# Limit on outstanding indirect DMAs on the Pool queue, in the sorted-row scatter and the output scatter

A Trainium2 kernel in raw Bass, reviewed for correctness before it was run.

## The reference

~~~python
import numpy as np
import jax
import jax.numpy as jnp
def _softmax(x, axis=-1):
    return jax.nn.softmax(x, axis=axis)
def _gelu(x):
    return jax.nn.gelu(x, approximate=True)
def _silu(x):
    return jax.nn.silu(x)
def _sigmoid(x):
    return jax.nn.sigmoid(x)
def _layernorm(x, axis=-1, eps=1e-05):
    m = jnp.mean(x, axis=axis, keepdims=True)
    v = jnp.var(x, axis=axis, keepdims=True)
    return (x - m) / jnp.sqrt(v + eps)
def _scatter_add(tgt, idx, src, axis=0):
    return tgt.at[idx].add(src)
def _segment_sum(src, seg, n):
    return jax.ops.segment_sum(src, seg, n)
kernel_name = 'mk_seq_postln_d1_jaxref_r8_bbe017'
def setup_inputs(seed: int=0):
    np.random.seed(seed)
    _w = jnp.asarray
    def _L0_attn_setup():
        import jax, jax.numpy as jnp
        import numpy as np
        B, L, D_IN, D_OUT, H = (4, 256, 128, 128, 16)
        DH = D_OUT // H
        EPS = 1e-06
        def _rmsnorm(x, w):
            var = jnp.mean(jnp.square(x), axis=-1, keepdims=True)
            return x * jax.lax.rsqrt(var + EPS) * w
        key = jax.random.key(seed)
        ks = jax.random.split(key, 12)
        s_in = 1.0 / np.sqrt(D_IN)
        s_out = 1.0 / np.sqrt(D_OUT)
        return {'x': jax.random.normal(ks[0], (B, L, D_IN), jnp.float32), 'Wq': jax.random.normal(ks[1], (D_OUT, D_IN), jnp.float32) * s_in, 'Wk': jax.random.normal(ks[2], (D_OUT, D_IN), jnp.float32) * s_in, 'Wv': jax.random.normal(ks[3], (D_OUT, D_IN), jnp.float32) * s_in, 'Wg': jax.random.normal(ks[4], (D_OUT, D_IN), jnp.float32) * s_in, 'Wb': jax.random.normal(ks[5], (D_OUT, D_IN), jnp.float32) * s_in, 'Wa': jax.random.normal(ks[6], (H, D_IN), jnp.float32) * s_in, 'dt_bias': jnp.ones((H,), jnp.float32), 'A_log': jnp.log(jax.random.uniform(ks[7], (H,), jnp.float32, 0.001, 16.0)), 'norm_w': jnp.ones((DH,), jnp.float32), 'Wo': jax.random.normal(ks[8], (D_OUT, D_OUT), jnp.float32) * s_out, 'bo': jnp.zeros((D_OUT,), jnp.float32)}
    _L0_attn_in = _L0_attn_setup()
    def _L0_ffn_setup():
        import jax, jax.numpy as jnp
        import numpy as np
        S, B, H, I, E = (64, 2, 128, 352, 8)
        key = jax.random.key(seed)
        ks = jax.random.split(key, 5)
        return {'hidden_states': jax.random.normal(ks[0], (S, B, H), dtype=jnp.float32), 'router_w': jax.random.normal(ks[1], (E, H), dtype=jnp.float32) * 0.02, 'gate_w': jax.random.normal(ks[2], (E, I, H), dtype=jnp.float32) * 0.02, 'up_w': jax.random.normal(ks[3], (E, I, H), dtype=jnp.float32) * 0.02, 'down_w': jax.random.normal(ks[4], (E, H, I), dtype=jnp.float32) * 0.02}
    _L0_ffn_in = _L0_ffn_setup()
    _d = {'L0_attn_x': _L0_attn_in['x'], 'L0_attn_Wq': _L0_attn_in['Wq'], 'L0_attn_Wk': _L0_attn_in['Wk'], 'L0_attn_Wv': _L0_attn_in['Wv'], 'L0_attn_Wg': _L0_attn_in['Wg'], 'L0_attn_Wb': _L0_attn_in['Wb'], 'L0_attn_Wa': _L0_attn_in['Wa'], 'L0_attn_dt_bias': _L0_attn_in['dt_bias'], 'L0_attn_A_log': _L0_attn_in['A_log'], 'L0_attn_norm_w': _L0_attn_in['norm_w'], 'L0_attn_Wo': _L0_attn_in['Wo'], 'L0_attn_bo': _L0_attn_in['bo'], 'L0_ffn_router_w': _L0_ffn_in['router_w'], 'L0_ffn_gate_w': _L0_ffn_in['gate_w'], 'L0_ffn_up_w': _L0_ffn_in['up_w'], 'L0_ffn_down_w': _L0_ffn_in['down_w']}
    _x0 = _d['L0_attn_x']
    _d['L0_attn_x'] = jax.random.normal(jax.random.fold_in(jax.random.key(seed), 1), (16, 512, 128), dtype=_x0.dtype)
    del _x0
    return _d
def reference(L0_attn_x, L0_attn_Wq, L0_attn_Wk, L0_attn_Wv, L0_attn_Wg, L0_attn_Wb, L0_attn_Wa, L0_attn_dt_bias, L0_attn_A_log, L0_attn_norm_w, L0_attn_Wo, L0_attn_bo, L0_ffn_router_w, L0_ffn_gate_w, L0_ffn_up_w, L0_ffn_down_w):
    def _L0_attn_ref(x, Wq, Wk, Wv, Wg, Wb, Wa, dt_bias, A_log, norm_w, Wo, bo):
        import jax, jax.numpy as jnp
        import numpy as np
        B, L, D_IN, D_OUT, H = (4, 256, 128, 128, 16)
        DH = D_OUT // H
        EPS = 1e-06
        def _rmsnorm(x, w):
            var = jnp.mean(jnp.square(x), axis=-1, keepdims=True)
            return x * jax.lax.rsqrt(var + EPS) * w
        b, l, _ = x.shape
        q = (x @ Wq.T).reshape(b, l, H, DH)
        k = (x @ Wk.T).reshape(b, l, H, DH)
        v = (x @ Wv.T).reshape(b, l, H, DH)
        gate = (x @ Wg.T).reshape(b, l, H, DH)
        beta = jax.nn.sigmoid(x @ Wb.T).reshape(b, l, H, DH)
        alpha = jnp.exp(-jnp.exp(A_log)[None, None, :] * jax.nn.softplus(x @ Wa.T + dt_bias))
        q = q / jnp.linalg.norm(q, axis=-1, keepdims=True) / np.sqrt(DH)
        k = k / jnp.linalg.norm(k, axis=-1, keepdims=True)
        def step(S, inp):
            k_t, q_t, v_t, beta_t, a_t = inp
            S = S * a_t[..., None, None]
            kv_mem = jnp.einsum('bhd,bhde->bhe', k_t, S)
            delta = (v_t - kv_mem) * beta_t
            S = S + k_t[..., :, None] * delta[..., None, :]
            y_t = jnp.einsum('bhd,bhde->bhe', q_t, S)
            return (S, y_t)
        tfirst = lambda a: jnp.moveaxis(a, 1, 0)
        S0 = jnp.zeros((b, H, DH, DH), x.dtype)
        _, ys = jax.lax.scan(step, S0, (tfirst(k), tfirst(q), tfirst(v), tfirst(beta), tfirst(alpha)))
        ys = jnp.moveaxis(ys, 0, 1)
        ctx = _rmsnorm(ys, norm_w) * jax.nn.silu(gate)
        ctx = ctx.reshape(b, l, D_OUT)
        return ctx @ Wo.T + bo
    def _L0_ffn_ref(hidden_states, router_w, gate_w, up_w, down_w):
        import jax, jax.numpy as jnp
        import numpy as np
        S, B, H, I, E = (64, 2, 128, 352, 8)
        router_logits = jnp.einsum('sbh,eh->sbe', hidden_states, router_w)
        routing_indices = jnp.argmax(router_logits, axis=-1)
        out = jnp.zeros_like(hidden_states)
        for e in range(E):
            mask = (routing_indices == e)[..., None]
            xe = jnp.where(mask, hidden_states, 0.0)
            g = jnp.einsum('sbh,ih->sbi', xe, gate_w[e])
            u = jnp.einsum('sbh,ih->sbi', xe, up_w[e])
            ye = jnp.einsum('sbi,hi->sbh', jax.nn.silu(g) * u, down_w[e])
            out = out + jnp.where(mask, ye, 0.0)
        return out
    x = L0_attn_x
    x = _layernorm(x + _L0_attn_ref(x, L0_attn_Wq, L0_attn_Wk, L0_attn_Wv, L0_attn_Wg, L0_attn_Wb, L0_attn_Wa, L0_attn_dt_bias, L0_attn_A_log, L0_attn_norm_w, L0_attn_Wo, L0_attn_bo), axis=-1)
    x = _layernorm(x + _L0_ffn_ref(x, L0_ffn_router_w, L0_ffn_gate_w, L0_ffn_up_w, L0_ffn_down_w), axis=-1)
    return x
_drawn_inputs = setup_inputs
def setup_inputs(seed=0):
    import zlib
    import numpy as np
    out = dict(_drawn_inputs(seed))
    spreads = {'L0_attn_dt_bias': (1.0, 0.6), 'L0_attn_norm_w': (1.0, 0.2), 'L0_attn_bo': (0.0, 0.1)}
    factors = {'L0_ffn_router_w': 6.232,
     'L0_ffn_gate_w': 5.903,
     'L0_ffn_up_w': 5.862,
     'L0_ffn_down_w': 5.863}
    for name, (base, spread) in spreads.items():
        noise = np.random.default_rng([zlib.crc32(name.encode()), seed]).standard_normal(out[name].shape)
        drawn = base * np.exp(spread * noise) if base else spread * noise
        out[name] = jnp.asarray(drawn.astype(out[name].dtype))
    for name, factor in factors.items():
        out[name] = (out[name] * factor).astype(out[name].dtype)
    return out
~~~

## The kernel before

This version passed the check below.

Parts that the change does not touch are left out, as marked.

~~~python
from contextlib import ExitStack
import concourse.bass as bass
from concourse import mybir
F32 = mybir.dt.float32
I32 = mybir.dt.int32
ALU = mybir.AluOpType
ACT = mybir.ActivationFunctionType
AX = mybir.AxisListType.X
P = 128
NB, L, D = 16, 512, 128
H, DH = 16, 8
T, C = 32, 4
NW, NCH = L // T, T // C
WN = NB * T
NN = NB * NCH
TW = WN // P
NT = NW * TW
E, I = 8, 352
IC = (I + P - 1) // P
MT = NT + E
REGION = NT * P + P
NF = NT + E - 1
WA = 7
TA = -(-(WA * TW * P - E * (P - 1)) // P)
LN_EPS, RMS_EPS = 1e-5, 1e-6
HV = NB // 2
CB = 4 * WN
# ... lines 28 to 30 left out
def block_kernel(nc, t):
    ctx = ExitStack()
    with ctx:
        def sb(name, shape, dt=F32):
            return ctx.enter_context(nc.sbuf_tensor(name, shape, dt))
        def sem(name):
            return ctx.enter_context(nc.semaphore(name))
# ... lines 38 to 77 left out
        def sa(name, shape):
            return att.enter_context(nc.sbuf_tensor(name, shape, F32))
# ... lines 80 to 94 left out
        z_relu, z_log = sa("z_relu", [P, 2 * T]), sa("z_log", [P, 2 * T])
        v_h = [sa(f"v_h{n}", [P, DH * 2 * C, NCH]) for n in range(3)]
        decays = two_a("decays", [P, 2, 9, NCH])
        k_gam = two_a("k_gam", [P, NCH, 2, C, DH])
        k_end = two_a("k_end", [P, NCH, 2, DH, C])
        solve = two_a("solve", [P, NCH, DH * 2, C, C])
        kkd = sa("kkd", [P, 96])
        prod = sa("prod", [P, 4, DH * 2 * C, DH + 1])
        mix = sa("mix", [P, DH * 2, C, C])
        upd = sa("upd", [P, DH * 2 * DH, C + 1])
        x_res = sa("x_res", [P, WN])
        gate = [sa(f"gate{n}", [P, WN]) for n in range(5)]
        q_gam = two_a("q_gam", [P, NCH, DH, 2, C])
        q_norm = [sa(f"q_norm{n}", [P, 2 * T]) for n in range(3)]
        qkd = two_a("qkd", [P, 160])
        s_keep = [sa(f"s_keep{n}", [P, DH, DH * 2]) for n in range(4)]
        d_keep = two_a("d_keep", [P, DH * 2, C, NCH])
        q_prod = two_a("q_prod", [P, 4, DH, DH * 2 * C])
        y_prod = sa("y_prod", [P, 10 * DH * 2 * NCH])
        y_sq = sa("y_sq", [P, DH, 2 * T])
        y_rms = sa("y_rms", [P, 2 * T])
        y_n = sa("y_n", [P, DH, 2 * T])
        y_ch = sa("y_ch", [P, WN])
        ctx_t = sa("ctx_t", [P, WN])
        post_sq = sa("post_sq", [P, TW, D])
        x1_ct = sa("x1_ct", [P, TW, P])
        psum = ctx.enter_context(nc.psum_tensor("banks", [P, 8, WN], F32))
        pb = [psum[:, n, :] for n in range(8)]
        chain_ps, y_ps, post_ps = pb[0:2], pb[2:4], pb[4]
        pre_ps = psum[:, 5:8, :]
        d_last = pre_ps[:, 0, :].rearrange("p (n j c) -> p n j c", j=C, c=NCH)
        s_const, s_setup, s_neg_a = sem("s_const"), sem("s_setup"), sem("s_neg_a")
        s_wk, s_early, s_zero, s_head = sem("s_wk"), sem("s_early"), sem("s_zero"), sem("s_head")
        s_xct = [sem(f"s_xct{n}") for n in range(2)]
        s_xres, s_fold = sem("s_xres"), sem("s_fold")
        s_kst, s_qst, s_vst, s_bst, s_zst, s_yst = (sem(f"s_{n}st") for n in "kqvbzy")
        s_kld, s_qld, s_vld, s_bld, s_zld, s_yld = (sem(f"s_{n}ld") for n in "kqvbzy")
        act, dve, pool, pe = (Steps(sem(f"s_{n}")) for n in ("act", "dve", "pool", "pe"))
        att.close()
        gate_up_we = sb("gate_up_we", [P, E, 2, I])
        down_we = sb("down_we", [P, IC, E, D])
        NR, NX, NV, NG, NH, NO = 32, 4, 24, 6, 3, 12
        PE_TAIL, ACT_TAIL, DVE_TAIL = 7, 6, 8
        w_tile = [sb(f"w_tile{n}", [P, I + IC * P]) for n in range(NG)]
        xs_t = [sb(f"xs_t{n}", [P, P]) for n in range(NX)]
        silu = two("silu", [P, IC * P])
        hid = [sb(f"hid{n}", [P, IC * P]) for n in range(NH)]
        res2_sq = two("res2_sq", [P, D + 1])
        var2, rstd2 = sb("var2", [P, NF]), sb("rstd2", [P, NF])
        xs = [sb(f"xs{n}", [P, D + 1]) for n in range(TA)]
        res2 = [sb(f"res2_{n}", [P, D + 1]) for n in range(TA)]
        xs += [sb(f"xs{n}", [P, D + 1]) for n in range(TA, NR)]
        res2 += [sb(f"res2_{n}", [P, D + 1]) for n in range(TA, NV)]
        rows_out = [sb(f"rows_out{n}", [P, D]) for n in range(NO)]
        side = pre_ps[:, 2, :]
        tail_cand, tail_before = (side[:, n:n + TW * E].rearrange("p (t e) -> p t e", e=E) for n in (2 * P, 2 * P + TW * E))
        tail_top, tail_place = side[:, 3 * P:3 * P + TW], side[:, 3 * P + TW:3 * P + 2 * TW]
        down_mean = side[:, 3 * P + 2 * TW:3 * P + 2 * TW + IC * E]
        cand, before = (chain_ps[n][:, 2 * P:2 * P + TW * E].rearrange("p (t e) -> p t e", e=E) for n in range(2))
        top, place_f = (chain_ps[n][:, 3 * P:3 * P + TW] for n in range(2))
        s_iota, s_wexp = sem("s_iota"), sem("s_wexp")
        s_table_a, s_table_b, s_fill, s_pad = sem("s_table_a"), sem("s_table_b"), sem("s_fill"), sem("s_pad")
        s_sorted_a, s_sorted = sem("s_sorted_a"), sem("s_sorted")
        s_xs, s_scat = [sem(f"s_xs{n}") for n in range(NR)], [sem(f"s_scat{n}") for n in range(NO)]
        s_w = [sem(f"s_w{n}") for n in range(NG)]
        s_wpad, s_wmean, s_wdown = sem("s_wpad"), sem("s_wmean"), sem("s_wdown")
        s_xturn, s_xt, s_gate, s_up, s_silu, s_hid, s_down, s_sum, s_var, s_rstd, s_norm = (
            sem(f"s_{n}") for n in ("xturn", "xt", "gate", "up", "silu", "hid", "down", "sum", "var2", "rstd2", "norm"))
        s_log, s_rstd_last = sem("s_log2"), sem("s_rstd_last")
        down_ps = pb[1:3]
        def turn_ps(tile):
            return pb[0] if tile < TA or tile % 2 == 0 else pb[7]
        def g_ps(tile):
            return pb[5] if tile < TA or tile % 2 == 0 else pb[3]
        def u_ps(tile):
            return pb[6] if tile < TA or tile % 2 == 0 else pb[4]
        def same_bank(tile):
            return tile - 1 if tile < TA else tile - 2
        def zv_ps(win):
            return post_ps if win == 2 else pre_ps[:, 2, :]
        def count_of(r):
            bank = post_ps if r < NW - 4 else pre_ps[:, 1, :] if r == NW - 4 else side
            return bank[:, 0:(TW + 1) * E]
        def end_of(r):
            return end_at[2] if r == WA else end_at[r % 2]
        n_table_a, n_steps_a, n_table_b = 14, 16, 18
        def table_a(eng, k):
            v = nc.vector
            at = 64
            counts, shifted, whole, ends = (side[0:1, at + n * E:at + (n + 1) * E] for n in range(4))
            past = side[0:1, at + 4 * E:at + 4 * E + TA * E].rearrange("p (s e) -> p s e", e=E)
            row, expert_ps = (side[0:1, at + 4 * E + TA * (E + n):at + 4 * E + TA * (E + n + 1)] for n in range(2))
            over_s = lambda x: x.unsqueeze(1).to_broadcast([1, TA, E])
            steps = iota_t[:, 0:TA].unsqueeze(2).to_broadcast([1, TA, E])
            if k:
                eng.wait_ge(s_table_a, k)
            else:
                eng.wait_ge(s_iota, 16)
            if k == 0:
                ins = v.tensor_copy(counts, end_of(WA)[0:1, :])
            if k == 1:
                ins = v.tensor_tensor(tiles_i[:, :], counts, region_at[0:1, :], ALU.subtract)
            if k == 2:
                ins = v.tensor_scalar(shifted.bitcast(I32), tiles_i[:, :], P.bit_length() - 1, None, ALU.logical_shift_right)
            if k == 3:
                ins = v.tensor_copy(whole, shifted.bitcast(I32))
            if k == 4:
                ins = v.tensor_tensor_scan(ends, ones[0:1, 0:E], whole, 0.0, ALU.mult, ALU.add)
            if k == 5:
                ins = v.tensor_tensor(past, over_s(ends), steps, ALU.is_le)
            if k == 6:
                ins = v.tensor_reduce(expert_f[:, 0:TA], past, AX, ALU.add)
            if k == 7:
                ins = v.tensor_reduce(expert_ps, past, AX, ALU.add)
            if k == 8:
                ins = v.tensor_scalar(coef[:, :], whole, -float(P), float(REGION), ALU.mult, ALU.add)
            if k == 9:
                ins = v.tensor_tensor(past, past, over_s(coef[:, :]), ALU.mult)
            if k == 10:
                ins = v.tensor_reduce(row, past, AX, ALU.add)
            if k == 11:
                ins = v.scalar_tensor_tensor(row, iota_t[:, 0:TA], float(P), row, ALU.mult, ALU.add)
            if k == 12:
                ins = v.scalar_tensor_tensor(row_expert[0][:, 0:TA], row, float(E), expert_f[:, 0:TA], ALU.mult, ALU.add)
            if k == 13:
                ins = v.tensor_copy(expert_at[0][:, 0:TA], expert_ps)
            if k == 14:
                ins = v.tensor_scalar(capped[:, 1:E + 1], ends, float(TA), None, ALU.min)
            if k == 15:
                ins = v.tensor_tensor(done_a[:, 0:E], capped[:, 1:E + 1], capped[:, 0:E], ALU.subtract)
            ins.then_inc(s_table_a, 1)
        def table_b(eng, first, last):
            v, SB = nc.vector, NF - TA
            past = side[0:1, 0:SB * E].rearrange("p (s e) -> p s e", e=E)
            row = side[0:1, SB * E:SB * E + SB]
            counts, shifted, whole = (side[0:1, SB * E + SB + n * E:SB * E + SB + (n + 1) * E] for n in range(3))
            over_s = lambda x: x.unsqueeze(1).to_broadcast([1, SB, E])
            for k in range(first, last):
                if k:
                    eng.wait_ge(s_table_b, k)
                if k == 0:
                    ins = v.tensor_copy(counts, end_of(NW)[0:1, :])
                if k == 1:
                    ins = v.tensor_copy(fill_at[:, :], counts)
                if k == 2:
                    ins = v.scalar_tensor_tensor(tiles_i[:, :], counts, float(P - 1), region_at[0:1, :], ALU.add, ALU.subtract)
                if k == 3:
                    ins = v.tensor_scalar(shifted.bitcast(I32), tiles_i[:, :], P.bit_length() - 1, None,
                                          ALU.logical_shift_right)
                if k == 4:
                    ins = v.tensor_copy(whole, shifted.bitcast(I32))
                if k == 5:
                    ins = v.tensor_tensor(whole, whole, done_a[:, 0:E], ALU.subtract)
                if k == 6:
                    ins = v.tensor_tensor_scan(counts, ones[0:1, 0:E], whole, 0.0, ALU.mult, ALU.add)
                if k == 7:
                    ins = v.tensor_tensor(past, over_s(counts), iota_t[:, 0:SB].unsqueeze(2).to_broadcast([1, SB, E]), ALU.is_le)
                if k == 8:
                    ins = v.tensor_reduce(expert_f[:, :], past[:, :, 0:E - 1], AX, ALU.add)
                if k == 9:
                    ins = v.tensor_copy(expert_at[1][:, :], expert_f[:, :])
                if k == 10:
                    ins = v.tensor_scalar(shifted, whole, -float(P), float(REGION), ALU.mult, ALU.add)
                if k == 11:
                    ins = v.scalar_tensor_tensor(shifted, done_a[:, 1:E + 1], float(P), shifted, ALU.mult, ALU.add)
                if k == 12:
                    ins = v.scalar_tensor_tensor(coef[:, :], done_a[:, 0:E], -float(P), shifted, ALU.mult, ALU.add)
                if k == 13:
                    ins = v.tensor_tensor(past, past, over_s(coef[:, :]), ALU.mult)
                if k == 14:
                    ins = v.tensor_reduce(row, past, AX, ALU.add)
                if k == 15:
                    ins = v.scalar_tensor_tensor(row, iota_t[:, 0:SB], float(P), row, ALU.mult, ALU.add)
                if k == 16:
                    ins = v.scalar_tensor_tensor(row, done_a[:, 0:1].to_broadcast([1, SB]), float(P), row, ALU.mult, ALU.add)
                if k == 17:
                    ins = v.scalar_tensor_tensor(row_expert[1][:, :], row, float(E), expert_f[:, :], ALU.mult, ALU.add)
                ins.then_inc(s_table_b, 1)
        def to_sorted(eng, t0, t1):
            for m in range(t0, t1):
                eng.indirect_dma_start(t["x_sorted"], bass.IndirectOffsetOnAxis(ap=place[:, m:m + 1], axis=0),
                                       x1_all[:, m, :], None).then_inc(s_sorted_a if m < WA * TW else s_sorted, 16)
        def after(eng, s, tile):
            if tile >= 0:
                eng.wait_ge(s, tile + 1)
        def after_scatter(eng, tile):
            if tile >= 0:
                eng.wait_ge(s_scat[tile % NO], 16 * (tile // NO + 1))
        def slot(tile):
            return (0, tile) if tile < TA else (1, tile - TA)
        place_of = {}
        def row_and_expert(eng, tile):
            if tile not in place_of:
                part, at = slot(tile)
                last = min(at + 4, (TA, NF - TA)[part])
                if part == 1 and at == 0:
                    eng.wait_ge(s_table_b, n_table_b)
                _, loaded = nc.values_load_multi_w_load_instructions(
                    row_expert[part][0:1, at:last], engines=[mybir.EngineType.SP], min_val=0,
                    max_val=(E * REGION + (E - 2) * P) * E + E - 1)
                place_of.update(zip(range(tile, tile + last - at), loaded))
            return place_of[tile]
        def load_weights(eng, tile):
            at = (row_and_expert(eng, tile) & (E - 1)) * (2 * I)
            after(eng, s_up, tile - NG)
            eng.dma_start(w_tile[tile % NG][:, 0:2 * I],
                          gate_up_we[:, :, :, :].rearrange("p e g i -> p (e g i)")[:, bass.ds(at, 2 * I)]) \
                .then_inc(s_w[tile % NG], 16)
        def load_rows(eng, tile):
            row = row_and_expert(eng, tile) >> (E.bit_length() - 1)
            after_scatter(eng, tile - NR)
            eng.dma_start(xs[tile % NR][:, :], t["x_sorted"][bass.ds(row, P), :]).then_inc(s_xs[tile % NR], 16)
        def fill_regions(eng):
            eng.wait_ge(s_table_b, 2)
            for half in range(2):
                _, starts = nc.values_load_multi_w_load_instructions(
                    fill_at[0:1, half * E // 2:(half + 1) * E // 2], engines=[mybir.EngineType.SP], min_val=0,
                    max_val=E * REGION - P)
                for row in starts:
                    eng.dma_start(t["x_sorted"][bass.ds(row, P), :], no_token[:, :]).then_inc(s_pad, 16)
        def finish_sync(eng):
            for tile in range(TA, TA + 4):
                load_weights(eng, tile)
            eng.wait_ge(s_sorted, 16 * (NT - WA * TW))
            eng.wait_ge(s_pad, 16 * (1 + E))
            for tile in range(TA, TA + NG):
                load_rows(eng, tile)
            load_weights(eng, TA + NG - 2)
            for tile in range(TA, NF):
                if tile + NG < NF:
                    load_rows(eng, tile + NG)
                if tile + NG - 1 < NF:
                    load_weights(eng, tile + NG - 1)
            for n in range(NO):
                eng.wait_ge(s_scat[n], 16 * len(range(n, NF, NO)))
        def expert_pe(eng, step):
            mm, tr = nc.tensor.matmul, nc.tensor.transpose
            tile = step + 3
            if tile < NF:
                eng.wait_ge(s_xs[tile % NR], 16 * (tile // NR + 1))
                after(eng, s_xt, same_bank(tile))
                tr(turn_ps(tile)[:, 0:P], xs[tile % NR][:, 0:D], ident[:, :]).then_inc(s_xturn, 1)
            tile = step + 2
            if 0 <= tile < NF:
                after(eng, s_xt, tile)
                eng.wait_ge(s_w[tile % NG], 16 * (tile // NG + 1))
                for g, ps, done, free in ((0, g_ps, s_gate, s_silu), (1, u_ps, s_up, s_hid)):
                    after(eng, free, same_bank(tile))
                    for c in range(IC):
                        last = mm(ps(tile)[:, c * P:(c + 1) * P],
                                  w_tile[tile % NG][:, g * I + c * P:g * I + (c + 1) * P],
                                  xs_t[tile % NX][:, :], start=True, stop=True)
                    last.then_inc(done, 1)
            tile = step
            if 0 <= tile:
                part, n = slot(tile)
                at = eng.value_load(expert_at[part][0:1, n:n + 1], min_val=0, max_val=E - 1) * P
                if tile == 0:
                    eng.wait_ge(s_wmean, 3)
                after(eng, s_hid, tile)
                after(eng, s_sum, tile - 2)
                for c in range(IC):
                    last = mm(down_ps[tile % 2][:, 0:D], hid[tile % NH][:, c * P:(c + 1) * P],
                              down_we[:, c, :, :].rearrange("p e d -> p (e d)")[:, bass.ds(at, D)],
                              start=(c == 0), stop=(c == IC - 1))
                last.then_inc(s_down, 1)
        def finish_pe(eng):
            for step in range(PE_TAIL, NF):
                expert_pe(eng, step)
        def expert_act(eng, step):
            A = nc.scalar.activation
            tile = step + 3
            if tile < NF:
                after(eng, s_xturn, tile)
                after(eng, s_up, tile - NX)
                A(xs_t[tile % NX][:, :], turn_ps(tile)[:, 0:P], ACT.Copy).then_inc(s_xt, 1)
            def squares():
                tile = step - 1
                if 0 <= tile < NF:
                    after(eng, s_sum, tile)
                    after(eng, s_var, tile - 2)
                    A(res2_sq[tile % 2][:, :], res2[tile % NV][:, :], ACT.Square, scale=D ** -0.5,
                      accum_out=var2[:, tile:tile + 1]).then_inc(s_var, 1)
            if step >= TA:
                squares()
            tile = step + 2
            if 0 <= tile < NF:
                after(eng, s_gate, tile)
                after(eng, s_hid, tile - 2)
                A(silu[tile % 2][:, :], g_ps(tile)[:, 0:IC * P], ACT.Silu).then_inc(s_silu, 1)
            if step < TA:
                squares()
        roots = [0, TA - 4, TA + 6, TA + 14, TA + 21, TA + 27] + list(range(TA + 31, NF - 3, 3))
        ROOTS_POOL = len(roots) - 1
        roots += [NF - 2, NF - 1, NF]
        NORM = TA + 1
        root_of = {tile: n for n in range(len(roots) - 1) for tile in range(roots[n], roots[n + 1])}
        def normed(step):
            if step < NORM:
                return 0
            done = max(n for n in range(len(roots)) if roots[n] <= (step if n > ROOTS_POOL else step - 2))
            return min(roots[done], 8 + (7 * (step - NORM) + 2) // 5)
        def finish_act(eng):
            def norm(tile):
                if tile < roots[ROOTS_POOL]:
                    after(eng, s_rstd, root_of[tile])
                else:
                    after(eng, s_rstd_last, root_of[tile] - ROOTS_POOL)
                after_scatter(eng, tile - NO)
                nc.scalar.activation(rows_out[tile % NO][:, :], res2[tile % NV][:, 0:D], ACT.Copy,
                                     scale=rstd2[:, tile:tile + 1]).then_inc(s_norm, 1)
            def last_root(n):
                first, last = roots[n], roots[n + 1]
                after(eng, s_var, last - 1)
                nc.scalar.activation(rstd2[:, first:last], var2[:, first:last], ACT.Ln).then_inc(s_log, 1)
                after(eng, s_log, n - ROOTS_POOL)
                nc.scalar.activation(rstd2[:, first:last], rstd2[:, first:last], ACT.Exp, scale=-0.5).then_inc(s_rstd_last, 1)
            for step in range(ACT_TAIL, NF + 1):
                if step == NORM:
                    for tile in range(normed(step)):
                        norm(tile)
                expert_act(eng, step)
                if step == NF - 3:
                    nc.scalar.preload_act_table_set("natural_log_exp_and_others")
                for n in range(ROOTS_POOL, len(roots) - 1):
                    if step == roots[n + 1]:
                        last_root(n)
                if step > NORM:
                    for tile in range(normed(step - 1), normed(step)):
                        norm(tile)
            assert normed(NF) == NF
        def finish_pool(eng):
            past_end = eng.to_reg(NT * P - 1)
            def scatter(tile):
                after(eng, s_norm, tile)
                eng.indirect_dma_start(t["out"],
                                       bass.IndirectOffsetOnAxis(ap=xs[tile % NR][:, D:D + 1].bitcast(I32), axis=0),
                                       rows_out[tile % NO][:, :], None, bounds_check=past_end, oob_is_err=False) \
                    .then_inc(s_scat[tile % NO], 16)
            sent = 0
            for n in range(ROOTS_POOL):
                a, b = roots[n], roots[n + 1]
                after(eng, s_var, b - 1)
                nc.gpsimd.tensor_tensor(rstd2[:, a:b], var2[:, a:b], minus_half[:, :].to_broadcast([P, b - a]), ALU.pow) \
                    .then_inc(s_rstd, 1)
                until = b - 3 if n > 5 else b - 5
                for tile in range(sent, until):
                    scatter(tile)
                sent = max(sent, until)
            for tile in range(sent, NF):
                scatter(tile)
        def expert_dve(eng, step):
            v = nc.vector
            tile = step - 1
            if 0 <= tile < NF:
                after(eng, s_down, tile)
                after(eng, s_norm, tile - NV)
                v.tensor_tensor(res2[tile % NV][:, 0:D], down_ps[tile % 2][:, 0:D], xs[tile % NR][:, 0:D], ALU.add) \
                    .then_inc(s_sum, 1)
            tile = step + 2
            if 0 <= tile < NF:
                after(eng, s_silu, tile)
                after(eng, s_up, tile)
                after(eng, s_down, tile - NH)
                v.tensor_tensor(hid[tile % NH][:, :], u_ps(tile)[:, 0:IC * P], silu[tile % 2][:, :], ALU.mult) \
                    .then_inc(s_hid, 1)
        def finish_dve(eng):
            v = nc.vector
            for n in range(TA, NV):
                v.memset(res2[n][:, D:D + 1], (LN_EPS * D) ** 0.5)
            for n, step in enumerate(range(DVE_TAIL, NF + 1)):
                expert_dve(eng, step)
                if n < 4:
                    table_b(eng, (7, 9, 13, 15)[n], (9, 13, 15, n_table_b)[n])
        def pads(eng):
            v = nc.vector
            for n in range(NG):
                v.memset(w_tile[n][:, 2 * I:I + IC * P], 0.0).then_inc(s_wpad, 1)
            for n in range(TA):
                v.memset(res2[n][:, D:D + 1], (LN_EPS * D) ** 0.5)
        w_down = down_we[:, :, :, :].rearrange("p c e d -> p (c e) d")
        def down_means(eng):
            v = nc.vector
            eng.wait_ge(s_wdown, 16)
            v.tensor_reduce(down_mean, w_down, AX, ALU.add).then_inc(s_wmean, 1)
            eng.wait_ge(s_wmean, 1)
            v.tensor_scalar(down_mean, down_mean, 1.0 / D, None, ALU.mult).then_inc(s_wmean, 1)
        def centre_down(eng):
            v = nc.vector
            eng.wait_ge(s_wmean, 2)
            v.tensor_tensor(w_down, w_down, down_mean.unsqueeze(2).to_broadcast([P, IC * E, D]), ALU.subtract) \
                .then_inc(s_wmean, 1)
        block = ctx.enter_context(nc.Block())
        def by_slot(tile):
            return tile.rearrange("p (b j c) -> p b c j", b=NB, j=C)
        def spread(flat):
            return flat.rearrange("(b m n) -> m b n", b=NB // 2, m=P)
        def packed(flat):
            return flat.rearrange("(m n) -> m n", m=P)
        v_dram, b_dram, y_dram, z_dram = (t["out"][(NW - 1 - k) * WN:(NW - k) * WN, :].rearrange("m d -> (m d)")
                                          for k in range(4))
        z_dram = z_dram[0:P * 2 * T]
        k_dram, q_dram = ([t[f"{m}_dram"][n].rearrange("p n -> (p n)") for n in range(2)] for m in "kq")
        s_prod, s_read, s_mix, s_delta, s_upd, s_state = (
            sem(f"s_{n}") for n in ("k_prod", "k_sum", "mix", "delta", "upd", "state"))
        SORTED = {w: max(w - 4, 0) for w in range(-2, NW - 2)}
        SORTED.update({NW - 2: 10, NW - 1: 13})
        CNT_LAST = 4 * TW
        class Body:
            def __init__(self, steps, eng, win, dry):
                self.steps, self.eng, self.dry = steps, eng, dry
                self.win, self.ahead, self.near, self.prv, self.old = win, win + 2, win + 1, win - 1, win - 2
                self.load, self.pre = 0 <= win + 2 < NW, 0 <= win + 1 < NW
                self.route = 0 <= win - 3 < NW - 3
                self.chain, self.post, self.out = 0 <= win < NW, 0 <= win - 1 < NW, 0 <= win - 2 < NW - 3
                self.last, self.tail, self.start = win == NW - 1, win == NW, win == -1
            def step(self, label, win, ins):
                if self.dry:
                    self.steps.at[label, win] = len(self.steps.at) + 1
                else:
                    ins().then_inc(self.steps.sem, 1)
            def wait(self, steps, label, win):
                if not self.dry and (label, win) in steps.at:
                    self.eng.wait_ge(steps.sem, steps.at[label, win])
            def wait_dma(self, s, n):
                if not self.dry and n > 0:
                    self.eng.wait_ge(s, 16 * n)
            def wait_chunks(self, s, n):
                if not self.dry and n > 0:
                    self.eng.wait_ge(s, n)
        def pe_body(b):
            w, a, n, p, o = b.win, b.ahead, b.near, b.prv, b.old
            mm, tr = nc.tensor.matmul, nc.tensor.transpose
            def project(label, m, bank, win=a):
                x = x_ct[win % 2][:, :].rearrange("p (b c j) -> p b c j", b=NB, j=C)
                b.step(label, win, lambda: mm(by_slot(bank), w_proj[:, m, :], x, start=True, stop=True))
            def project_heads(label, bank, win=a):
                out = bank[0:H, :].rearrange("p (b j c) -> p b c j", b=NB, j=C)
                x = x_ct[win % 2][:, :].rearrange("p (b c j) -> p b c j", b=NB, j=C)
                b.step(label, win, lambda: mm(out, w_a[:, :], x, start=True, stop=True))
            def k_norms(bank, win):
                b.step("nk", win, lambda: mm(bank, heads[:, :], k_sq[:, :], start=True, stop=True))
            def lag_sums(label, win, out, first, last):
                def go():
                    for d in range(DH):
                        i = mm(out[:, first:last], ident[:, :], kkqk[:, d, first:last], start=(d == 0), stop=(d == DH - 1))
                    if win == 0 and first:
                        for d in range(DH):
                            i = mm(out[:, last:last + 64], ident[:, :], y_sq[:, d, :], start=(d == 0), stop=(d == DH - 1))
                    return i
                b.step(label, win, go)
            def start_up():
                k_at, q_at, z_at, v_at, b_at, g_at = pb[5], pb[6], pb[7], post_ps, y_ps[0], y_ps[1]
                if not b.dry:
                    b.eng.wait_ge(s_zero, 2)
                    for _ in range(3):
                        mm(chain_ps[1][:, 0:2 * P], no_token[:, 0:P], ctx_t[:, 0:2 * P], start=True, stop=True)
                    b.eng.wait_ge(s_wk, 16)
                b.wait_dma(s_xct[0], 1)
                project("k", 1, k_at, 0)
                if not b.dry:
                    b.eng.wait_ge(s_early, n_early)
                project_heads("z", z_at, 0)
                b.wait(act, "k_sq", 0)
                k_norms(chain_ps[1], 0)
                project("q", 0, q_at, 0)
                project("b", 4, b_at, 0)
                project("g", 3, g_at, 0)
                project("v", 2, v_at, 0)
                b.wait_dma(s_xct[1], 1)
                b.wait(dve, "k_n", 0)
                project("k", 1, k_at, 1)
                b.wait(act, "tanh", 0)
                project("b", 4, b_at, 1)
                b.wait(act, "silu", 0)
                project("g", 3, g_at, 1)
                b.wait(act, "z_s", 0)
                project_heads("z", z_at, 1)
                b.wait(act, "kq_s", 0)
                project("q", 0, q_at, 1)
                b.wait(dve, "v_s", 0)
                project("v", 2, v_at, 1)
                b.wait(act, "k_ln", 0)
                b.wait(act, "k_sq", 1)
                k_norms(chain_ps[1], 1)
                if not b.dry:
                    b.eng.wait_ge(s_const, n_const)
                b.wait(dve, "kk3", 0)
                lag_sums("kk", 0, chain_ps[0][:, 256:512], 0, 96)
            def y_chunks(win, m):
                out = y_ps[win % 2].rearrange("p (n c) -> p c n", c=NCH)[:, 4 * m:4 * m + 4, :]
                def go():
                    for d in range(DH):
                        i = mm(out, ident[:, :], q_prod[m][:, :, d, :], start=(m == 0 and d == 0),
                               stop=(d == DH - 1), skip_group_check=True)
                    return i
                b.step(f"y{m}", win, go)
            def y_deltas(label="y"):
                y = y_ps[p % 2].rearrange("p (n m) -> p n m", m=C * NCH)
                def go():
                    at = 0
                    for d in range(C):
                        size = (C - d) * NCH
                        i = mm(y[:, :, d * NCH:], ident[:, :], y_prod[:, at:at + DH * 2 * size], start=False, stop=True,
                               skip_group_check=True)
                        at += DH * 2 * size
                    return i
                b.step(label, p, go)
            def post_of(win):
                return pre_ps[:, 1, :] if win == NW - 2 else post_ps
            def residual(win):
                bank = post_of(win)
                def go():
                    mm(bank, ident[:, :], bias_o[:, :].unsqueeze(1).to_broadcast([P, TW, D]),
                       start=True, stop=False, skip_group_check=True)
                    for i in range(TW):
# ... lines 611 to 812 left out
        def act_body(b):
            w, a, n, p, o = b.win, b.ahead, b.near, b.prv, b.old
            A = nc.scalar.activation
# ... lines 816 to 1616 left out
        def sp_body(b):
# ... lines 1618 to 1716 left out
            if b.tail:
# ... lines 1718 to 1720 left out
                for tile in range(3):
                    load_weights(e, tile)
                e.wait_ge(s_sorted_a, 16 * WA * TW)
                for tile in range(5):
                    load_rows(e, tile)
# ... lines 1726 to 1849 left out
def kernel(**inputs):
# ... lines 1851 to 1861 left out
    arrays = {
# ... lines 1863 to 1873 left out
        "iota_e": _np.tile(_np.arange(E, dtype=f), (P, 1)), "iota_t": _np.arange(MT, dtype=f)[None, :],
# ... lines 1875 to 1878 left out
    dram = {k: nc.dram_tensor(f"in_{k}", v.shape, _mybir.dt.from_np(v.dtype), kind="ExternalInput").ap()
# ... lines 1880 to 1884 left out
    dram["k_dram"] = [nc.dram_tensor(f"k_dram{n}", (P, WN), F32, kind="Internal").ap() for n in range(2)]
    dram["q_dram"] = [nc.dram_tensor(f"q_dram{n}", (P, WN), F32, kind="Internal").ap() for n in range(2)]
    dram["x_sorted"] = nc.dram_tensor("x_sorted", (E * (REGION + P), D + 1), F32, kind="Internal").ap()
    dram["out"] = nc.dram_tensor("out_0", (NT * P, D), F32, kind="ExternalOutput").ap()
# ... lines 1889 to 1893 left out
~~~

## The change

The kernel scatters normalised tokens into `x_sorted` and finished rows into `out` with indirect DMAs issued from GpSimd. The change keeps at most about two of these in flight, so that the Pool queue's descriptor space is not filled by a long burst. `to_sorted` waits on the running counts of `s_sorted_a` and `s_sorted` before it issues tile `m`. `scatter` waits for the output scatter of two tiles earlier.

~~~diff
--- before.py
+++ after.py
@@ -271,8 +271,12 @@
                     ins = v.scalar_tensor_tensor(row_expert[1][:, :], row, float(E), expert_f[:, :], ALU.mult, ALU.add)
                 ins.then_inc(s_table_b, 1)
         def to_sorted(eng, t0, t1):
             for m in range(t0, t1):
+                if m >= WA * TW + 2:
+                    eng.wait_ge(s_sorted, 16 * (m - 1 - WA * TW))
+                elif 2 <= m < WA * TW:
+                    eng.wait_ge(s_sorted_a, 16 * (m - 1))
                 eng.indirect_dma_start(t["x_sorted"], bass.IndirectOffsetOnAxis(ap=place[:, m:m + 1], axis=0),
                                        x1_all[:, m, :], None).then_inc(s_sorted_a if m < WA * TW else s_sorted, 16)
         def after(eng, s, tile):
             if tile >= 0:
@@ -426,8 +430,9 @@
         def finish_pool(eng):
             past_end = eng.to_reg(NT * P - 1)
             def scatter(tile):
                 after(eng, s_norm, tile)
+                after_scatter(eng, tile - 2)
                 eng.indirect_dma_start(t["out"],
                                        bass.IndirectOffsetOnAxis(ap=xs[tile % NR][:, D:D + 1].bitcast(I32), axis=0),
                                        rows_out[tile % NO][:, :], None, bounds_check=past_end, oob_is_err=False) \
                     .then_inc(s_scat[tile % NO], 16)
~~~

## The check

The check is the build for the chip, then a run in the instruction-level simulator with its race detector on. The run must end, and the outputs must be finite and agree with the reference within bounds. The ways it can end:

A. it passes
B. a data race: two accesses to the same memory (SBUF, PSUM or DRAM) that nothing orders, a PSUM bank conflict among them
C. a semaphore race: a wait that different increments can meet, or an increment or clear that is not ordered with a wait and can change what the wait sees
D. deadlock or hang: instructions wait on each other for ever, whether the build finds the cycle, the simulator stops, or the run times out
E. NaN or inf turns up in an output or on the way
F. wrong values: finite, but they differ from the reference by more than the check allows
G. a read of memory that was never written or still holds another tile's data, or an access out of bounds
H. the build refuses the kernel: no space, an operand or instruction that the hardware rules do not allow, or a check of the builder such as low-precision accumulation
I. the chip stops the program with an error

## The review, before the run

The arithmetic, addresses and shapes are untouched. The risk is in the added waits: whether they can be met, and by which increments.

**Output scatter.** `after_scatter(eng, tile - 2)` waits for `s_scat[(tile - 2) % 12] >= 16 * ((tile - 2) // 12 + 1)`.
- The next increment of that semaphore comes from scatter `tile + 10`, which the same engine issues later. Only scatter `tile - 2` can be in flight on it, so one increment meets the wait.
- Scatter `tile - 2` was issued earlier on Pool, and its completion needs nothing that Pool does afterwards. No cycle arises with `s_norm`, `s_rstd` or ACT's `after_scatter(eng, tile - NO)`. Safe.

**Sorted scatter, counts.** `WA * TW` is 28 and `NT` is 64.
- For `2 <= m < 28` the wait is `16 * (m - 1)` on `s_sorted_a`. By then DMAs 0..m-1 have been issued, which is `m` increments of 16.
- For `m >= 30` the wait is `16 * (m - 29)` on `s_sorted`, with `m - 28` DMAs issued.
- Tiles 28 and 29 have no wait, which fits the fresh semaphore. If the callers walk `m` upward, as the `SORTED` table suggests, every target is reachable and nothing deadlocks.
- The final targets, `16 * WA * TW` = 448 and `16 * (NT - WA * TW)` = 576, still equal the total increments.

**Sorted scatter, who meets the wait.** This place deserves the least trust. All tiles of a part share one semaphore.
- At `m = 2` the wait is `s_sorted_a >= 16`, while DMAs 0 and 1 are both outstanding. Nothing orders DMA 1's increment after DMA 0's. The wait can be met by DMA 0, by DMA 1, or by a mix such as 10 + 6.
- At `m = 3` the target is 32. The earlier wait did not establish which DMA had finished, so the ambiguity continues.
- `m = 30` repeats it on `s_sorted >= 16`, with 28 and 29 in flight.
- As a guess, tiles 0 to 3 probably go out together and the overlap is real.

The Trainium skill's page "DMA: Bandwidth & Descriptors" says a DMA's 16 counts come from engines that finish independently. It says that a partial wait on a semaphore shared by two in-flight DMAs can pass early, and asks for one semaphore per in-flight slot. Sharing the Pool queue does not order completions.

The rest of the kernel follows that rule. It has `s_xs` per `NR` slot, `s_w` per `NG` slot and `s_scat` per `NO` slot. `s_sorted_a` is split from `s_sorted`, so that SP waits only for each one's full total. `s_pad` is likewise awaited at its full `16 * (1 + E)`. The new waits in `to_sorted` are the only visible partial waits on a DMA semaphore with several increments outstanding.

**Data effect.** An early pass would only loosen the limit. `x1_all` and `place` are distinct per tile, and the readers of `x_sorted` still wait for the full counts. Values should stay right. A detector that judges the wait itself would still report it.

**Other points found safe.**
- DRAM ordering: `load_rows` still follows the total counts, and `fill_regions` is unchanged.
- `xs` reuse: SP still waits for `after_scatter(eng, tile - NR)` before it overwrites the index column.
- `rows_out` reuse: ACT still waits for the scatter 12 tiles back.
- No new PSUM access, buffer, allocation or dtype, so nothing is added for the build to refuse.
- No new read of unwritten memory.

The main way this passes is a detector that takes one Pool queue's DMAs as completing in order. The per-slot `s_scat` on that same queue suggests that it does not.

Chances: A 0.24, B 0.03, C 0.66, D 0.04, E 0.00, F 0.01, G 0.01, H 0.01, I 0.00.

Forecast: C.

## The result

The version failed with a semaphore race.

~~~text
SemaphoreRace: Pool (I-10940) waits for semaphore $133 s_sorted_a >= 16, which can be met by Pool (I-10772) (incremented it to 16) and also by Pool (I-10856) (incremented it to 32): on hardware the wait may pass after either.
~~~

## The repair

A later version passed the same check. Against the failing version:

~~~diff
--- before.py
+++ after.py
@@ -148,19 +148,19 @@
         rows_out = [sb(f"rows_out{n}", [P, D]) for n in range(NO)]
         side = pre_ps[:, 2, :]
         tail_cand, tail_before = (side[:, n:n + TW * E].rearrange("p (t e) -> p t e", e=E) for n in (2 * P, 2 * P + TW * E))
         tail_top, tail_place = side[:, 3 * P:3 * P + TW], side[:, 3 * P + TW:3 * P + 2 * TW]
         down_mean = side[:, 3 * P + 2 * TW:3 * P + 2 * TW + IC * E]
         cand, before = (chain_ps[n][:, 2 * P:2 * P + TW * E].rearrange("p (t e) -> p t e", e=E) for n in range(2))
         top, place_f = (chain_ps[n][:, 3 * P:3 * P + TW] for n in range(2))
         s_iota, s_wexp = sem("s_iota"), sem("s_wexp")
         s_table_a, s_table_b, s_fill, s_pad = sem("s_table_a"), sem("s_table_b"), sem("s_fill"), sem("s_pad")
-        s_sorted_a, s_sorted = sem("s_sorted_a"), sem("s_sorted")
+        s_sorted_a, s_sorted = ([sem(f"s_sorted_{part}{n}") for n in range(2)] for part in "ab")
         s_xs, s_scat = [sem(f"s_xs{n}") for n in range(NR)], [sem(f"s_scat{n}") for n in range(NO)]
         s_w = [sem(f"s_w{n}") for n in range(NG)]
         s_wpad, s_wmean, s_wdown = sem("s_wpad"), sem("s_wmean"), sem("s_wdown")
         s_xturn, s_xt, s_gate, s_up, s_silu, s_hid, s_down, s_sum, s_var, s_rstd, s_norm = (
             sem(f"s_{n}") for n in ("xturn", "xt", "gate", "up", "silu", "hid", "down", "sum", "var2", "rstd2", "norm"))
         s_log, s_rstd_last = sem("s_log2"), sem("s_rstd_last")
         down_ps = pb[1:3]
         def turn_ps(tile):
             return pb[0] if tile < TA or tile % 2 == 0 else pb[7]
@@ -266,24 +266,23 @@
                 if k == 15:
                     ins = v.scalar_tensor_tensor(row, iota_t[:, 0:SB], float(P), row, ALU.mult, ALU.add)
                 if k == 16:
                     ins = v.scalar_tensor_tensor(row, done_a[:, 0:1].to_broadcast([1, SB]), float(P), row, ALU.mult, ALU.add)
                 if k == 17:
                     ins = v.scalar_tensor_tensor(row_expert[1][:, :], row, float(E), expert_f[:, :], ALU.mult, ALU.add)
                 ins.then_inc(s_table_b, 1)
         def to_sorted(eng, t0, t1):
             for m in range(t0, t1):
-                if m >= WA * TW + 2:
-                    eng.wait_ge(s_sorted, 16 * (m - 1 - WA * TW))
-                elif 2 <= m < WA * TW:
-                    eng.wait_ge(s_sorted_a, 16 * (m - 1))
+                part, n = (s_sorted_a, m) if m < WA * TW else (s_sorted, m - WA * TW)
+                if n >= 2:
+                    eng.wait_ge(part[n % 2], 16 * (n // 2))
                 eng.indirect_dma_start(t["x_sorted"], bass.IndirectOffsetOnAxis(ap=place[:, m:m + 1], axis=0),
-                                       x1_all[:, m, :], None).then_inc(s_sorted_a if m < WA * TW else s_sorted, 16)
+                                       x1_all[:, m, :], None).then_inc(part[n % 2], 16)
         def after(eng, s, tile):
             if tile >= 0:
                 eng.wait_ge(s, tile + 1)
         def after_scatter(eng, tile):
             if tile >= 0:
                 eng.wait_ge(s_scat[tile % NO], 16 * (tile // NO + 1))
         def slot(tile):
             return (0, tile) if tile < TA else (1, tile - TA)
         place_of = {}
@@ -313,19 +312,20 @@
             for half in range(2):
                 _, starts = nc.values_load_multi_w_load_instructions(
                     fill_at[0:1, half * E // 2:(half + 1) * E // 2], engines=[mybir.EngineType.SP], min_val=0,
                     max_val=E * REGION - P)
                 for row in starts:
                     eng.dma_start(t["x_sorted"][bass.ds(row, P), :], no_token[:, :]).then_inc(s_pad, 16)
         def finish_sync(eng):
             for tile in range(TA, TA + 4):
                 load_weights(eng, tile)
-            eng.wait_ge(s_sorted, 16 * (NT - WA * TW))
+            for n in range(2):
+                eng.wait_ge(s_sorted[n], 16 * len(range(n, NT - WA * TW, 2)))
             eng.wait_ge(s_pad, 16 * (1 + E))
             for tile in range(TA, TA + NG):
                 load_rows(eng, tile)
             load_weights(eng, TA + NG - 2)
             for tile in range(TA, NF):
                 if tile + NG < NF:
                     load_rows(eng, tile + NG)
                 if tile + NG - 1 < NF:
                     load_weights(eng, tile + NG - 1)
@@ -1719,19 +1719,20 @@
                 y_store()
                 y_load()
                 return
             if b.tail:
                 e.wait_ge(s_table_a, n_table_a)
                 e.wait_ge(s_wexp, 32)
                 e.wait_ge(s_wpad, NG)
                 for tile in range(3):
                     load_weights(e, tile)
-                e.wait_ge(s_sorted_a, 16 * WA * TW)
+                for n in range(2):
+                    e.wait_ge(s_sorted_a[n], 16 * WA * TW // 2)
                 for tile in range(5):
                     load_rows(e, tile)
                 load_weights(e, 3)
                 y_store()
                 y_load()
                 for tile in range(4, 17):
                     load_weights(e, tile)
                     load_rows(e, tile + 1)
                 fill_regions(e)
~~~

## Why

**The fault.** `to_sorted` sends every tile of one part to one semaphore: `.then_inc(s_sorted_a if m < WA * TW else s_sorted, 16)`. The change adds partial waits on that shared count, `eng.wait_ge(s_sorted_a, 16 * (m - 1))` and `eng.wait_ge(s_sorted, 16 * (m - 1 - WA * TW))`.

A target of 16 on `s_sorted_a` arises from `16 * (m - 1)` only at m = 2, so I-10940 is the wait in front of tile 2. At that point two DMAs count on the semaphore. The tool names both: I-10772 "incremented it to 16" and I-10856 "incremented it to 32". By those totals they are the first two DMAs of part a, tiles 0 and 1 if the callers go upward from zero. The calls are left out.

The author's code means "tile 0 has finished". What it tests is "16 increments have come from anywhere". Nothing before that wait makes tile 1's DMA count after tile 0's. Issue order on the Pool queue is not completion order. The wait can therefore pass after either DMA, which is the message.

The same arithmetic repeats for m = 3 to 27. Before tile m, the m earlier DMAs owe 16·m counts and the wait asks for 16·(m − 1). The missing 16 may belong to one DMA or be split over several. The wait at m = 30 on `s_sorted` has the same shape. The tool reported one wait; the others follow from the code and were not reported in the run shown.

**The repair.** Two semaphores per part replace one: `([sem(f"s_sorted_{part}{n}") for n in range(2)] for part in "ab")`. Tile n of a part counts on `part[n % 2]`, and tile n waits for `part[n % 2]` to reach `16 * (n // 2)`.
- At n = 2 the wait is `part[0]` ≥ 16, and only tile 0 has counted there.
- At n = 3 it is `part[1]` ≥ 16, and only tile 1 has.
- At n = 4 it is `part[0]` ≥ 32. Tile 2 was issued after tile 0's 16 had arrived, so only tile 2 can supply the second 16.

By induction each wait has at most one outstanding DMA on its semaphore, and it names exactly tile n − 2. This is a cure. The wait now establishes what it was meant to, and at most two DMAs of a part are in flight after each issue.

The two edits on the SP side follow from the split. Part a has `WA * TW` = 28 tiles, 14 per semaphore, so `16 * WA * TW // 2` = 224 is each full total. Part b has 64 − 28 = 36 tiles, 18 per semaphore, so each total is 288. These waits still ask for every increment, as the single 448 and 576 did.

**What had nothing to do with it.** The other half of the change, `after_scatter(eng, tile - 2)` in `scatter`, is untouched by the repair, which passed. It uses `s_scat[tile % NO]`, one semaphore per slot of 12. The next count there comes from scatter `tile + 10`, issued later by the same engine.

**Not settled.** The evidence does not show how closely tiles 0 and 1 follow each other in time. It also does not show whether the wait passed early in the simulated run, or what values that run would have given: the message names a possibility, not a wrong result.

## On a chip

The early pass can happen on a chip: the Trainium skill's page "DMA: Bandwidth & Descriptors" says that a wait on a semaphore shared by two DMAs in flight can pass before the earlier one has fully landed. By the code shown the harm to the values looks small, because each tile reads its own `place[:, m:m + 1]` and `x1_all[:, m, :]` and SP waits for the full totals before it loads from `x_sorted`, so only the limit of two in flight is broken. Whether a looser limit could overfill the Pool queue's descriptor space is not shown.

## The review in hindsight

The review forecast C and named the wait that the tool named. The deciding step was "At `m = 2` the wait is `s_sorted_a >= 16`, while DMAs 0 and 1 are both outstanding. Nothing orders DMA 1's increment after DMA 0's." It counted increments issued against the target and asked which of them could make up the number, instead of stopping at "reachable".

It also separated the two halves of the change correctly. It cleared `after_scatter(eng, tile - 2)` because the next count on that slot comes ten scatters later, and the repair leaves that line alone.

One supporting step was weaker than it sounds: "tiles 0 to 3 probably go out together". The use of `SORTED` is left out, and the instruction numbers in the message (10772, 10856, 10940) are evenly spaced and not adjacent, so this was neither needed nor confirmed. The ambiguity needs only that tile 1 is issued before the wait and that nothing orders its count after tile 0's.

## What to carry to other kernels

When a change adds a wait to limit DMAs in flight, count for each wait how many DMAs have been issued on that semaphore and not yet been proved complete. If the target is below the total of all counts issued on that semaphore so far and more than one DMA is outstanding, with nothing ordering their counts, the wait does not say which has finished. For a depth of k, rotate k semaphores and wait for the full count so far on the slot about to be used again; keep the final waits at each semaphore's full total. A shared counter awaited at its full total, before any later DMA is issued on it, does not have this ambiguity; a partial wait added while several of its DMAs are outstanding and unordered brings it in.
